# A change to a kernel

A Trainium2 kernel in raw Bass. Each change is traced through the code before it is run; then its result is given, and at the end why.

## The inputs

From the reference program:

~~~python
kernel_name = 'mk_decoder_postln_d1_seqx_r8_b4ac10'
~~~

The reference program's inputs, by name, type and shape:

~~~text
x: float32 [32, 128, 128]
ctx_1024: float32 [32, 128, 128]
L0_attn_weight: float32 [2048, 128]
L0_xattn_Wq: float32 [128, 128]
L0_xattn_bq: float32 [128]
L0_xattn_Wk: float32 [128, 128]
L0_xattn_bk: float32 [128]
L0_xattn_Wv: float32 [128, 128]
L0_xattn_bv: float32 [128]
L0_xattn_Wo: float32 [128, 128]
L0_xattn_bo: float32 [128]
L0_ffn_wqkv: float32 [2, 128, 1536]
L0_ffn_q_scale: float32 [2, 64]
L0_ffn_k_scale: float32 [2, 64]
L0_ffn_wo: float32 [2, 512, 128]
L0_ffn_ln_g: float32 [2, 128]
L0_ffn_ln_b: float32 [2, 128]
L0_ffn_w1: float32 [2, 128, 682]
L0_ffn_b1: float32 [2, 682]
L0_ffn_w2: float32 [2, 341, 128]
L0_ffn_b2: float32 [2, 128]
~~~

## The kernel

This version passes the check below. Parts that the changes do not touch are left out, as marked.

~~~python
from contextlib import ExitStack
import numpy as np
import concourse.bass as bass
from concourse import mybir
F32 = mybir.dt.float32
BF16 = mybir.dt.bfloat16
ALU = mybir.AluOpType
ACT = mybir.ActivationFunctionType
AX = mybir.AxisListType
T = 128
D = 128
H = 16
HD = D // H
GH = 4
G = H // GH
LH = 8
LD = 64
INNER = LH * LD
HID = 341
FC = (114, 114, 113)
FO = (0, 114, 228)
WINDOW = 64
EPS = 1e-5
MASKED = -1e30
STEP = 16
MLP_LAG = 2 * STEP
LETTERS = ("ADMO", "BENP")
SKEW = {"S": 1, "C": 2, "A": 3, "D": 3, "M": 3, "O": 4, "B": 4, "E": 4, "N": 5, "P": 5}
Z_LAG = tuple(STEP * (SKEW[letter] - SKEW["S"]) for letter in "AB")
SETS = ((0, 3), (3, 3), (6, 3), (9, 3), (12, 3), (15, 1))
SET_UP = (2, 2, 2, 2, 2, 6)
C_ID = 0
C_HOT = C_ID + 128
C_ROW = C_HOT + GH
C_FIRST = C_ROW + GH
C_SHIFT = C_FIRST
C_MASKN = C_SHIFT + 128
C_BAND = C_MASKN + 256
C_OWN = C_BAND + 128
C_COS = C_OWN + GH * 128
C_SIN = C_COS + 2 * LD
C_END = C_SIN + 2 * LD
ORDER_TENSOR = (
    "ONOAAONABSPPBABPZSZBCSAAZCSDSCZSCBBSCSECSDDSSDCSDEEMCCECME")
ORDER_VECTOR = (
    "NNNONOAAAAAPBBBPSSABSBOSCCCDDCCDDCCBDSSSEDESESESSSSESESSDMPSMMCPCSMCCESC")
ORDER_SCALAR = (
    "KOAANBSAPBASZZBBCAAZSYCSSDZDSSBBDCDECEDDCEEDCCEEEM")
ORDER_GPSIMD = (
    "NNSBASAAAABABBBBDDCEEMPMSCO")
def shape_constants():
    c = np.zeros((128, C_END), np.float32)
    p = np.arange(128)
    c[:, C_ID:C_ID + 128] = np.eye(128)
    c[:, C_SHIFT:C_SHIFT + 128] = np.eye(128, k=1)
    i, j = p[:, None], p[None, :]
    allowed = (j <= i) & (j >= i - WINDOW)
    band = np.abs(i - j) <= WINDOW
    for half in range(2):
        rows = p % 64 + 64 * half
        c[:, C_MASKN + 128 * half:C_MASKN + 128 * half + 128] = np.where(allowed[rows], 0.0, MASKED)
        cols = slice(64 - 64 * half, 128 - 64 * half)
        c[:, C_BAND + 64 * half:C_BAND + 64 * half + 64] = np.where(band[rows][:, cols], 0.0, MASKED)
    c[:, C_HOT:C_HOT + GH] = p[:, None] % 32 == np.arange(GH)
    c[:, C_ROW:C_ROW + GH] = (p[:, None] // HD) % GH == np.arange(GH)
    for n in range(GH):
        c[:, C_OWN + 128 * n:C_OWN + 128 * (n + 1)] = (p // HD) % GH == n
    half = np.arange(0, LD, 2, dtype=np.float32)
    inv = np.float32(1.0) / np.float32(10000.0) ** (half / np.float32(LD))
    t = np.arange(T, dtype=np.float32)
    freq = t[:, None] * inv[None, :]
    freq = np.concatenate([freq, freq], axis=-1)
    base = (half + np.float32(0.4 * LD)) / np.float32(1.4 * LD)
    power = (t - T // 2) / np.float32(WINDOW // 2)
    scale = base[None, :] ** power[:, None]
    scale = np.concatenate([scale, scale], axis=-1)
    sign = np.where(np.arange(LD) < LD // 2, -1.0, 1.0).astype(np.float32)
# ... lines 78 to 82 left out
    return c
def again(v):
    return not (isinstance(v, int) and v == 0)
def behind(v, back):
    return not isinstance(v, int) or v > back
def weave(order, parts):
    for letter in order:
        if letter in parts:
            next(parts[letter], None)
    for letter, part in parts.items():
        assert next(part, "end") == "end", (letter, "has steps that the order does not place")
class Stage:
    pass
def decoder_kernel(nc, x, ctx_in, consts, w_heads, wqT, bq, wkT, bk, wvT, bv, woT, bo,
                   wqkv, q_scale, k_scale, wo, ln_g, ln_b, w1, b1, w2, b2, out):
    B = x.shape[0]
    LAST = 5
    x_rows = x.rearrange("b t d -> (b t) d")
    ctx_rows = ctx_in.rearrange("b t d -> (b t) d")
    out_rows = out.rearrange("b t d -> (b t) d")
    with ExitStack() as ctx:
        def sb(name, shape, dt=F32):
            return ctx.enter_context(nc.sbuf_tensor(name, shape, dt))
        def sem(name):
            return ctx.enter_context(nc.semaphore(name))
        con = sb("con", [128, C_END])
        ident = con[:, C_ID:C_ID + 128]
        shift_m = con[:, C_SHIFT:C_SHIFT + 128]
        head_rows = con[:, C_ROW:C_ROW + GH].unsqueeze(2).to_broadcast([128, GH, 128])
        own = con[:, C_OWN:C_OWN + GH * 128].rearrange("p (j c) -> p j c", j=GH)
        ident_b = sb("ident_b", [128, 128], BF16)
        mask_n = [sb(f"mask_n{half}", [128, GH, 128], BF16) for half in range(2)]
        mask_w = [sb(f"mask_w{half}", [128, GH, 64], BF16) for half in range(2)]
        hot_b = sb("hot_b", [128, GH, 128], BF16)
        half_neg = sb("half_neg", [128, H])
        warm = sb("warm", [128, 2])
        wz = sb("wz", [128, H * 128])
        wq_s, wk_s, wv_s, wo_s = (sb(n, [128, 128]) for n in ("wq_s", "wk_s", "wv_s", "wo_s"))
        bv_r, bo_r = (sb(n, [128, 128]) for n in ("bv_r", "bo_r"))
        bq_c, bk_c = (sb(n, [128, 1]) for n in ("bq_c", "bk_c"))
        wqkv_s = [sb(f"wqkv_s{l}", [128, 3 * INNER]) for l in range(2)]
        wo3_s = [sb(f"wo3_s{l}", [128, LH // 2, 128]) for l in range(2)]
        w1_r = [sb(f"w1_r{l}", [128, 2 * HID]) for l in range(2)]
# ... lines 126 to 141 left out
        prep_v = sem("prepared_by_vector")
# ... lines 143 to 145 left out
        def stage(name):
            s = Stage()
            s.ps = ctx.enter_context(nc.psum_tensor(f"{name}_ps", [128, 1024], F32))
            s.b0, s.b1 = s.ps[:, 0:512], s.ps[:, 512:1024]
            s.xT_psum = sem(f"{name}_xT_psum")
            s.xT_ready = sem(f"{name}_xT_ready")
            s.scores_n_psum = sem(f"{name}_scores_n_psum")
            s.max_done = sem(f"{name}_max_done")
            s.scores_t_psum = sem(f"{name}_scores_t_psum")
            s.exp_done = sem(f"{name}_exp_done")
            s.resid = sem(f"{name}_resid")
            return s
        def norm_signals(s, name):
            s.moments = sem(f"{name}_moments")
            s.rstd = sem(f"{name}_rstd")
            s.normed = sem(f"{name}_normed")
        def local_signals(s, name):
# ... lines 163 to 174 left out
            s.qT_ready = sem(f"{name}_qT_ready")
            s.kT_psum = sem(f"{name}_kT_psum")
            s.kT_ready = sem(f"{name}_kT_ready")
            s.bias_ready = sem(f"{name}_bias_ready")
            s.inverse = sem(f"{name}_inverse")
            s.weights = sem(f"{name}_weights")
            s.eT_psum = sem(f"{name}_eT_psum")
            s.eT_ready = sem(f"{name}_eT_ready")
            s.av_psum = sem(f"{name}_av_psum")
            s.oT_ready = sem(f"{name}_oT_ready")
            s.proj_psum = sem(f"{name}_proj_psum")
            s.mid_done = sem(f"{name}_mid_done")
            s.mid_bias = sem(f"{name}_mid_bias")
            s.mid_moments = sem(f"{name}_mid_moments")
            s.mid_rstd = sem(f"{name}_mid_rstd")
            s.shifted_psum = sem(f"{name}_shifted_psum")
            s.hT_psum = sem(f"{name}_hT_psum")
            s.hT_ready = sem(f"{name}_hT_ready")
            s.hnorm = sem(f"{name}_hnorm")
            s.mlp_in_psum = sem(f"{name}_mlp_in_psum")
            s.gelu_done = sem(f"{name}_gelu_done")
            s.hid_done = sem(f"{name}_hid_done")
            s.mlp_psum = sem(f"{name}_mlp_psum")
        SELF, CROSS = stage("self"), stage("cross")
        LOC = [stage("local0"), stage("local1")]
        norm_signals(SELF, "self")
        norm_signals(CROSS, "cross")
        norm_signals(LOC[1], "local1")
        for l in range(2):
            local_signals(LOC[l], f"local{l}")
        SELF.z_psum = sem("self_z_psum")
# ... lines 206 to 227 left out
        LOC[0].kept = sem("local0_kept")
        LOC[1].base_bias = sem("local1_base_bias")
# ... lines 230 to 261 left out
        for l, s in enumerate(LOC):
# ... lines 263 to 270 left out
            s.sq = sb(f"{n}_sq", [128, 2, LH, LD])
            s.cosp = sb(f"{n}_cosp", [128, 2, LH, LD])
            s.k_hat_t = s.cosp[:, 0, :, :].rearrange("p h d -> p (h d)")
            s.q_hat = s.cosp[:, 1, :, :].rearrange("p h d -> p (h d)")
            s.sinp = sb(f"{n}_sinp", [128, 2, LH, LD])
            s.v = sb(f"{n}_v", [128, LH, LD])
            s.kT = sb(f"{n}_kT", [128, LH // 2, 128])
            s.qT = sb(f"{n}_qT", [128, LH // 2, 128])
            s.m = sb(f"{n}_m", [128, 2, LH // 2])
            s.bias = sb(f"{n}_bias", [128, 2, LH // 2])
            s.den = sb(f"{n}_den", [128, 2, LH // 2])
            s.rd = sb(f"{n}_rd", [128, 2, LH // 2])
            s.e = sb(f"{n}_e", [128, 2, LH // 2, 128])
            s.eT = sb(f"{n}_eT", [128, 2, LH // 2, 128])
            s.oT = sb(f"{n}_oT", [128, LH // 2, 128])
            s.mid = sb(f"{n}_mid", [128, 128])
            s.midb = sb(f"{n}_midb", [128, 128])
            s.hn = sb(f"{n}_hn", [128, 128])
            s.hT = sb(f"{n}_hT", [128, 128])
            s.gate = sb(f"{n}_gate", [128, 3, 128])
            s.hid = s.gate
            s.base = sb(f"{n}_base", [128, 128])
        LOC[0].keep = sb("local0_keep", [128, 128])
        LOC[1].out = sb("local1_out", [128, 128])
        block = ctx.enter_context(nc.Block())
        def loop(eng, iteration, prepare_local, before):
            fill = LAST + 1
            for n in range(fill):
                if n == before:
                    prepare_local()
                iteration(STEP * n)
            if B > fill:
                with eng.Fori(STEP * fill, STEP * B, STEP) as i:
                    iteration(i)
            for n in range(max(B, fill), B + LAST):
                iteration(STEP * n)
        def at(i, skew):
            if isinstance(i, int):
                v = i - STEP * skew
                return v if 0 <= v < STEP * B else None
            return i - STEP * skew if skew else i
        def lent(v):
            return min(v + MLP_LAG + STEP, STEP * B) if isinstance(v, int) else v + MLP_LAG + STEP
        def sample_rows(a, v):
            if isinstance(v, int):
                return a[v * (T // STEP):v * (T // STEP) + T, :]
            return a.rearrange("(b t) d -> b t d", t=T)[bass.ds(v // STEP, 1), :, :].rearrange("b t d -> (b t) d")
        SETUP = [
# ... lines 319 to 323 left out
        SETUP_LOCAL = []
# ... lines 325 to 330 left out
                (w2_s[l][0:FC[0], 0:2, :], w2[l][0:2 * FC[0], :].rearrange("(c p) n -> p c n", p=FC[0])),
                (w2_s[l][0:FC[2], 2, :], w2[l][2 * FC[0]:HID, :]),
            ]
            for half in range(2):
                for c in range(3):
                    lo = half * HID + FO[c]
                    SETUP_LOCAL.append((b1_r[l][0:FC[c], 3 * half + c:3 * half + c + 1],
                                        b1[l][lo:lo + FC[c]].rearrange("(p a) -> p a", a=1)))
            for k, s in enumerate((k_scale, q_scale)):
                SETUP_LOCAL.append((scale_r[l][:, k, :], s[l].partition_broadcast(128)))
                for a in range(2):
                    SETUP_LOCAL.append((scale_x[l][:, k, 32 * a:32 * a + 32],
                                        s[l][32 * (1 - a):32 * (1 - a) + 32].partition_broadcast(128)))
        LOADED = 16 * len(SETUP)
        LOCAL_LOADED = 16 * len(SETUP_LOCAL)
        PREP_V_FIXED = 8
        PREP_V_LOCAL = 14
        PREP_V_BIAS = 22
        N_PREP_P = 5
        def stages(eng, order, prepare_local, self_stage, cross_stage, attention_head, attention_tail, mlp_head, mlp_tail, self_values=None, gelu_table=None, exp_table=None):
            def iteration(i):
                parts = {}
                if at(i, SKEW["S"]) is not None:
                    parts["S"] = self_stage(at(i, SKEW["S"]))
                    if self_values is not None:
                        parts["Z"] = self_values(at(i, SKEW["S"]))
                if at(i, SKEW["C"]) is not None:
                    parts["C"] = cross_stage(at(i, SKEW["C"]))
                for l in range(2):
                    for letter, part in zip(LETTERS[l], (attention_head, attention_tail, mlp_head, mlp_tail)):
                        v = at(i, SKEW[letter])
                        if v is not None:
                            parts[letter] = part(l, v)
                if gelu_table is not None and (at(i, SKEW["O"]) is not None or at(i, SKEW["P"]) is not None):
                    parts["K"] = gelu_table()
                    parts["Y"] = exp_table()
                weave(order, parts)
            loop(eng, iteration, prepare_local, 3)
        @block.sync
        def _(sp):
            def prepare():
                for tile, source in SETUP:
                    sp.dma_start(tile, source).then_inc(loaded, 16)
            def prepare_local():
                for tile, source in SETUP_LOCAL:
                    sp.dma_start(tile, source).then_inc(local_loaded, 16)
            def iteration(i):
                v = at(i, 0)
                if v is not None:
                    if again(v):
                        sp.wait_ge(SELF.x_copied, v)
                    sp.dma_start(SELF.xin[:, :], sample_rows(x_rows, v)).then_inc(SELF.x_loaded, 16)
                    if not again(v):
                        sp.dma_start(con[:, 0:C_FIRST], consts[:, 0:C_FIRST]).then_inc(first_loaded, 16)
                        prepare()
                v = at(i, 1)
                if v is not None:
                    if again(v):
                        sp.wait_ge(CROSS.cT_psum, v)
                    sp.dma_start(CROSS.cin[:, :], sample_rows(ctx_rows, v)).then_inc(CROSS.c_loaded, 16)
                v = at(i, 5)
                if v is not None:
                    sp.wait_ge(LOC[1].normed, v + STEP)
                    sp.dma_start(sample_rows(out_rows, v), LOC[1].out[:, :]).then_inc(stored, 16)
            loop(nc.sync, iteration, prepare_local, 2)
            sp.wait_ge(stored, STEP * B)
        @block.tensor
        def _(pe):
            pe.wait_ge(first_loaded, 16)
            pe.wait_ge(prep_v, PREP_V_FIXED)
            def prepare_local():
                pe.wait_ge(local_loaded, LOCAL_LOADED)
                pe.wait_ge(SELF.z_ready, min(Z_LAG[0], STEP * B))
                for l in range(2):
                    for half in range(2):
                        for c in range(3):
                            lo = half * HID + FO[c]
                            last = nc.tensor.matmul(LOC[l].b0[0:FC[c], 3 * half + c:3 * half + c + 1],
                                                    w1_r[l][:, lo:lo + FC[c]], lb_c[l][:, :], start=True, stop=True)
                last.then_inc(prep_mm, 1)
                pe.wait_ge(prep_v, PREP_V_BIAS)
            def scores_bank(s, g):
                return s.odd if g % 2 else s.even
            def mask_band(s, pair, done):
                for g in pair:
                    r = 64 * (g % 2)
                    cells = scores_bank(s, g).rearrange("p (j t) -> p j t", j=GH)
                    for half in range(2):
                        last = nc.tensor.matmul(cells[64 * half:64 * half + 64, :, 64 - 64 * half:128 - 64 * half],
                                                ident_b[r:r + 64, r:r + 64], mask_w[half][r:r + 64, :, :],
                                                start=False, stop=True, skip_group_check=True)
                    last.then_inc(done, 4)
            def mask_local(s):
                for a, bank in enumerate((s.b0, s.b1)):
                    rows = slice(64 * a, 64 * a + 64)
                    for half in range(2):
                        last = nc.tensor.matmul(bank[64 * half:64 * half + 64, :], ident_b[rows, rows], mask_n[half][rows, :, :],
                                         start=False, stop=True, skip_group_check=True)
                    last.then_inc(s.scores_n_psum, 8)
            def head_scores(s, pair):
                for j in range(GH):
                    for g in pair:
                        rows = slice(32 * g, 32 * g + 32)
                        last = nc.tensor.matmul(scores_bank(s, g)[:, 128 * j:128 * j + 128], s.qmb[rows, j, :], s.kb[rows, :],
                                                start=(j == 0), stop=(j == GH - 1 and not s.windowed), skip_group_check=True)
                        if j == GH - 1 and not s.windowed:
                            last.then_inc(s.scores_n_psum, 4)
                if s.windowed:
                    mask_band(s, pair, s.scores_n_psum)
# ... lines 440 to 498 left out
            def self_values(v):
                s = SELF
                for g in range(G):
# ... lines 502 to 513 left out
                    nc.tensor.matmul(LOC[l].b1 if g % 2 else LOC[l].b0, s.kT[:, :], wz[:, 512 * g:512 * g + 512],
                                     start=True, stop=True).then_inc(s.z_psum, 4)
                    yield
            def cross_stage(v):
# ... lines 518 to 529 left out
                pe.wait_ge(s.xT_ready, v + STEP)
                nc.tensor.matmul(s.b0[:, 0:128], wk_s[:, :], s.xT[:, 0:128], start=True, stop=True).then_inc(s.k_psum, STEP)
                nc.tensor.matmul(s.b1[:, 0:128], wq_s[:, :], s.xT[:, 128:256], start=True, stop=True)
                nc.tensor.matmul(s.b1[:, 128:256], s.xT[:, 0:128], wv_s[:, :], start=True, stop=True).then_inc(s.qv_psum, STEP)
                yield
                yield from core16(s, v)
# ... lines 536 to 553 left out
            def z_gone(l, v, g):
                w = v + Z_LAG[l]
                if not isinstance(v, int) or w < STEP * B:
                    pe.wait_ge(SELF.z_ready, w + 4 * g + 4)
            def attention_head(l, v):
# ... lines 559 to 562 left out
                if again(v):
                    pe.wait_ge(s.mid_done, v)
                nc.tensor.transpose(s.b1[:, 0:128], s.x[:, :], ident).then_inc(s.xT_psum, STEP)
                yield
# ... lines 567 to 590 left out
            def attention_tail(l, v):
# ... lines 592 to 607 left out
                pe.wait_ge(s.eT_ready, v + STEP)
                for p in range(LH // 2):
                    for a in range(2):
                        last = nc.tensor.matmul(s.b0[64 * a:64 * a + 64, 128 * p:128 * p + 128], s.v[:, 2 * p + a, :],
                                                s.eT[:, a, p, :], start=True, stop=True)
                last.then_inc(s.av_psum, STEP)
                yield
                pe.wait_ge(s.oT_ready, v + STEP)
                for p in range(LH // 2):
                    last = nc.tensor.matmul(s.b1[:, 0:128], s.oT[:, p, :], wo3_s[l][:, p, :],
                                            start=(p == 0), stop=(p == LH // 2 - 1))
                last.then_inc(s.proj_psum, STEP)
                yield
            def mlp_head(l, v):
                s = LOC[l]
                pe.wait_ge(s.mid_done, v + STEP)
                if l == 0:
                    pe.wait_ge(SELF.acc, lent(v))
                else:
                    pe.wait_ge(CROSS.resid, lent(v))
                nc.tensor.matmul(s.m0[:, 0:64], shift_m, s.mid[:, 64:128], start=True, stop=True)\
                    .then_inc(s.shifted_psum, STEP)
                yield
                pe.wait_ge(s.hnorm, v + STEP)
                nc.tensor.transpose(s.m1[:, 0:128], s.hn[:, :], ident).then_inc(s.hT_psum, STEP)
                yield
            def mlp_tail(l, v):
                s = LOC[l]
                pe.wait_ge(s.hT_ready, v + STEP)
                for c in range(3):
                    lo = HID + FO[c]
                    last = nc.tensor.matmul(s.m0[0:FC[c], 128 * c:128 * c + 128], w1_s[l][:, lo:lo + FC[c]],
                                            s.hT[:, :], start=True, stop=True)
                last.then_inc(s.mlp_in_psum, 8)
                yield
                for c in range(3):
                    last = nc.tensor.matmul(s.m1[0:FC[c], 128 * c:128 * c + 128], w1_s[l][:, FO[c]:FO[c] + FC[c]],
                                            s.hT[:, :], start=True, stop=True)
                last.then_inc(s.mlp_in_psum, 8)
                yield
                pe.wait_ge(s.hid_done, v + STEP)
                for c in range(3):
                    last = nc.tensor.matmul(s.m0[:, 0:128], s.hid[0:FC[c], c, :], w2_s[l][0:FC[c], c, :],
                                            start=(c == 0), stop=(c == 2))
                last.then_inc(s.mlp_psum, STEP)
                yield
# ... lines 654 to 656 left out
        def _(act):
            for g in range(G):
                act.dma_start(wz[:, 512 * g:512 * g + 512], w_heads[:, 512 * g:512 * g + 512]).then_inc(wz_loaded[g], 16)
            act.wait_ge(prep_v, PREP_V_FIXED)
            nc.scalar.activation(warm[:, 0:1], SELF.z[:, 0, 128:129], ACT.Exp)
            def prepare_local():
                act.wait_ge(prep_v, PREP_V_BIAS)
            def shifts(s, v):
                act.wait_ge(s.neg_psum, v + STEP)
                nc.scalar.activation(s.negT[:, :], s.even.bitcast(BF16)[:, 0:128], ACT.Copy).then_inc(s.neg_ready, STEP)
            def exps(s, v, k):
                g = s.pairs[k // 2][k % 2]
                act.wait_ge(s.scores_t_psum, v + 4 * k + 4)
                nc.scalar.activation(s.e[:, GH * g:GH * g + GH, :], (s.odd if g % 2 else s.even).rearrange("p (j t) -> p j t", j=GH),
                                     ACT.Exp, scale=1.0 / float(np.sqrt(HD))).then_inc(s.exp_done, 4)
            def self_stage(v):
                s = SELF
# ... lines 674 to 685 left out
            def self_values(v):
                s = SELF
                for g in range(G):
                    bank = LOC[g // 2].b1 if g % 2 else LOC[g // 2].b0
                    act.wait_ge(s.z_psum, v + 4 * g + 4)
                    nc.scalar.activation(s.z[:, GH * g:GH * g + GH, 0:128], bank.rearrange("p (j n) -> p j n", j=GH), ACT.Copy)\
                        .then_inc(s.z_ready, 4)
                    yield
# ... lines 694 to 750 left out
            def mlp_head(l, v):
                s = LOC[l]
                act.wait_ge(s.hT_psum, v + STEP)
                nc.scalar.activation(s.hT[:, :], s.m1[:, 0:128], ACT.Copy).then_inc(s.hT_ready, STEP)
                yield
            def mlp_tail(l, v):
                s = LOC[l]
                act.wait_ge(s.mlp_in_psum, v + 8)
                for c in range(3):
                    last = nc.scalar.activation(s.gate[0:FC[c], c, :], s.m0[0:FC[c], 128 * c:128 * c + 128], ACT.Gelu,
                                                bias=b1_s[l][0:FC[c], 3 + c:4 + c])
                last.then_inc(s.gelu_done, STEP)
                yield
            def gelu_table():
                nc.scalar.activation(warm[:, 1:2], warm[:, 0:1], ACT.Gelu)
                yield
            def exp_table():
                nc.scalar.activation(warm[:, 1:2], warm[:, 0:1], ACT.Exp)
                yield
            stages(nc.scalar, ORDER_SCALAR, prepare_local, self_stage, cross_stage, attention_head, attention_tail, mlp_head, mlp_tail,
                   self_values=self_values, gelu_table=gelu_table, exp_table=exp_table)
        @block.vector
        def _(dve):
            nc.vector.memset(SELF.z[:, :, 128:129], 1.0).then_inc(prep_v, 1)
            for s in (SELF, CROSS):
                nc.vector.memset(s.neg[:, :], 0.0).then_inc(prep_v, 1)
            nc.vector.memset(CROSS.vm[:, :], 0.0).then_inc(prep_v, 1)
            for s in LOC:
                nc.vector.memset(s.xT[64:128, 0:1], 0.0).then_inc(prep_v, 1)
                nc.vector.memset(s.ss[:, :, 1:2], 1e-24).then_inc(prep_v, 1)
            dve.wait_ge(loaded, LOADED)
            dve.wait_ge(prep_p, 1)
            def prepare_local():
                dve.wait_ge(prep_v, PREP_V_FIXED)
                dve.wait_ge(local_loaded, LOCAL_LOADED)
                for l in range(2):
                    nc.vector.tensor_scalar(w1_s[l][:, :], w1_r[l][:, :], lg_c[l][:, :], None, ALU.mult).then_inc(prep_v, 1)
                for l in range(2):
                    nc.vector.tensor_tensor(cos_t[l][:, :, :], scale_r[l][:, :, :],
                                            con[:, C_COS:C_COS + 2 * LD].rearrange("p (a d) -> p a d", a=2), ALU.mult)\
                        .then_inc(prep_v, 1)
                    nc.vector.tensor_tensor(sin_t[l][:, :, :], scale_x[l][:, :, :],
                                            con[:, C_SIN:C_SIN + 2 * LD].rearrange("p (a d) -> p a d", a=2), ALU.mult)\
                        .then_inc(prep_v, 1)
                dve.wait_ge(prep_mm, 1)
                for l in range(2):
                    for c0, c1, f in ((0, 2, FC[0]), (2, 3, FC[2]), (3, 5, FC[0]), (5, 6, FC[2])):
                        nc.vector.tensor_tensor(b1_s[l][0:f, c0:c1], LOC[l].b0[0:f, c0:c1], b1_r[l][0:f, c0:c1], ALU.add)\
                            .then_inc(prep_v, 1)
            def head_max(s, v, k):
                g = s.pairs[k // 2][k % 2]
                dve.wait_ge(s.scores_n_psum, v + 4 * k + 4)
                nc.vector.tensor_reduce(s.neg[:, 32 * g:32 * g + GH],
                                        (s.odd if g % 2 else s.even).rearrange("p (j t) -> p j t", j=GH), AX.X, ALU.max,
                                        negate=True).then_inc(s.max_done, 4)
            def moments(s, v):
                dve.wait_ge(s.resid, v + STEP)
                nc.vector.bn_stats(s.st[:, 0, :], s.r[:, :]).then_inc(s.moments, 8)
                yield
                dve.wait_ge(s.moments, v + 8)
                nc.vector.bn_aggr(s.mv[:, :], s.st[:, 0, :]).then_inc(s.moments, 4)
                dve.wait_ge(s.moments, v + 12)
                nc.vector.tensor_scalar(s.ve[:, :], s.mv[:, 1:2], EPS, None, ALU.add).then_inc(s.moments, 4)
            def normalise(s, v, out):
                dve.wait_ge(s.rstd, v + STEP)
                nc.vector.tensor_scalar(out, s.r[:, :], s.mv[:, 0:1], s.rs[:, :], ALU.subtract, ALU.mult)\
                    .then_inc(s.normed, STEP)
            def self_stage(v):
# ... lines 819 to 822 left out
                for n, (h0, hn) in enumerate(SETS):
                    bank = (s.b0 if n % 2 else s.b1)[:, 0:129 * hn].rearrange("p (j n) -> p j n", n=129)
                    dve.wait_ge(s.av_psum, v + (STEP if n == 5 else 2 * n + 2))
                    nc.vector.reciprocal(s.rd[:, h0:h0 + hn].unsqueeze(2), bank[:, :, 128:129]).then_inc(s.rden, SET_UP[n])
                    yield
                    dve.wait_ge(s.rden, v + (STEP if n == 5 else 2 * n + 2))
                    for j in range(hn):
# ... lines 830 to 836 left out
                        else:
                            nc.vector.scalar_tensor_tensor(out=s.y[:, h % 2, :], in0=bank[:, j, 0:128], scalar=s.rd[:, h:h + 1],
                                                           in1=before, op0=ALU.mult, op1=ALU.add).then_inc(s.acc, 1)
                    yield
                dve.wait_ge(s.acc, v + STEP)
                nc.vector.tensor_tensor(s.r[:, :], s.y[:, 0, :], s.y[:, 1, :], ALU.add).then_inc(s.resid, STEP)
                yield from moments(s, v)
                yield
# ... lines 845 to 849 left out
            def cross_stage(v):
# ... lines 851 to 853 left out
                nc.vector.scalar_tensor_tensor(out=s.qmb[:, :, :], in0=query, scalar=bq_c[:, :], in1=head_rows,
                                               op0=ALU.add, op1=ALU.mult).then_inc(s.low, STEP)
                yield
                cells = s.vm[:, :].rearrange("p (j r) -> p j r", r=136)[:, :, 0:128].rearrange("p j (g x) -> p j g x", g=G)
                nc.vector.tensor_tensor(cells[:, :, :, 0:HD], s.b1[:, 128:256].rearrange("p (g j d) -> p j g d", g=G, j=GH),
                                        bv_r[:, :].rearrange("p (g j d) -> p j g d", g=G, j=GH), ALU.add).then_inc(s.v_own, STEP)
                yield
                nc.vector.scalar_tensor_tensor(out=s.qm[:, :, :], in0=query, scalar=bq_c[:, :], in1=head_rows,
                                               op0=ALU.add, op1=ALU.mult).then_inc(s.q_wide, STEP)
                yield
                for g in range(G):
# ... lines 865 to 870 left out
                dve.wait_ge(s.av_psum, v + STEP)
                nc.vector.tensor_tensor(s.o[:, :], s.b0[:, 0:128], s.o[:, :], ALU.mult).then_inc(s.o_ready, STEP)
                yield
                dve.wait_ge(s.proj_psum, v + STEP)
                dve.wait_ge(s.x_bias, v + STEP)
                nc.vector.tensor_tensor(s.r[:, :], s.b1[:, 0:128], s.xb[:, :], ALU.add).then_inc(s.resid, STEP)
                yield from moments(s, v)
                yield
                if again(v):
                    dve.wait_ge(LOC[0].kept, v)
                    dve.wait_ge(LOC[0].mid_done, v)
                normalise(s, v, LOC[0].x[:, :])
                yield
            def attention_head(l, v):
                s = LOC[l]
                for a, bank in enumerate((s.b0, s.b1)):
# ... lines 887 to 893 left out
                    nc.vector.tensor_tensor(
                        s.sinp[:, a, :, :].rearrange("p h (u d) -> p h u d", u=2), halves[:, :, ::-1, :],
                        sin_t[l][:, a, :].rearrange("p (u d) -> p u d", u=2).unsqueeze(1).to_broadcast([128, LH, 2, LD // 2]),
                        ALU.mult).then_inc(s.turned, 4)
                    yield
                    nc.vector.tensor_reduce(s.ss[:, LH * a:LH * a + LH, 0:1], s.sq[:, a, :, :], AX.X, ALU.add)\
# ... lines 900 to 904 left out
            def attention_tail(l, v):
                s = LOC[l]
                for a, bank in enumerate((s.b0, s.b1)):
                    dve.wait_ge(s.scores_n_psum, v + 8 * a + 8)
                    nc.vector.tensor_reduce(s.m[:, a, :], bank.rearrange("p (c t) -> p c t", c=LH // 2), AX.X, ALU.max, negate=True)\
                        .then_inc(s.max_done, 8)
                    yield
                    dve.wait_ge(s.max_done, v + 8 * a + 8)
                    dve.wait_ge(s.rnorm_q, v + STEP)
                    nc.vector.tensor_tensor(s.bias[:, a, :], s.m[:, a, :], s.rq[:, a, :], ALU.mult).then_inc(s.bias_ready, 8)
                    yield
                for a in range(2):
                    dve.wait_ge(s.exp_done, v + 8 * a + 8)
                    nc.vector.reciprocal(s.rd[:, a, :], s.den[:, a, :]).then_inc(s.inverse, 8)
                    yield
                dve.wait_ge(s.proj_psum, v + STEP)
                if again(v):
                    dve.wait_ge(s.hnorm, v)
                    dve.wait_ge(s.mid_bias, v)
                nc.vector.tensor_tensor(s.mid[:, :], s.b1[:, 0:128], s.x[:, :], ALU.add).then_inc(s.mid_done, STEP)
                yield
            def mlp_head(l, v):
                s = LOC[l]
                dve.wait_ge(s.mid_done, v + STEP)
                nc.vector.bn_stats(s.st[:, 0, :], s.mid[:, 0:64]).then_inc(s.mid_moments, 4)
                yield
                dve.wait_ge(s.shifted_psum, v + STEP)
                nc.vector.bn_stats(s.st[:, 1, :], s.m0[:, 0:64]).then_inc(s.mid_moments, 4)
                yield
                dve.wait_ge(s.mid_moments, v + 8)
                nc.vector.bn_aggr(s.mv2[:, :], s.st[:, :, :].rearrange("p a b -> p (a b)")).then_inc(s.mid_moments, 4)
                dve.wait_ge(s.mid_moments, v + 12)
                nc.vector.tensor_scalar(s.ve2[:, :], s.mv2[:, 1:2], EPS, None, ALU.add).then_inc(s.mid_moments, 4)
                yield
                dve.wait_ge(s.mid_rstd, v + STEP)
                nc.vector.tensor_scalar(s.hn[:, 0:64], s.mid[:, 0:64], s.mv2[:, 0:1], s.rs2[:, :],
                                        ALU.subtract, ALU.mult).then_inc(s.hnorm, 8)
                nc.vector.tensor_scalar(s.hn[:, 64:128], s.m0[:, 0:64], s.mv2[:, 0:1], s.rs2[:, :],
                                        ALU.subtract, ALU.mult).then_inc(s.hnorm, 8)
                yield
            def mlp_tail(l, v):
                s = LOC[l]
                dve.wait_ge(s.mlp_in_psum, v + STEP)
                dve.wait_ge(s.gelu_done, v + STEP)
                for c in range(3):
                    last = nc.vector.scalar_tensor_tensor(
                        out=s.hid[0:FC[c], c, :], in0=s.m1[0:FC[c], 128 * c:128 * c + 128], scalar=b1_s[l][0:FC[c], c:c + 1],
                        in1=s.gate[0:FC[c], c, :], op0=ALU.add, op1=ALU.mult)
                last.then_inc(s.hid_done, STEP)
                yield
                dve.wait_ge(s.mlp_psum, v + STEP)
                dve.wait_ge(s.mid_bias, v + STEP)
                if l == 0:
                    if again(v):
                        dve.wait_ge(LOC[1].mid_done, v)
                    nc.vector.tensor_tensor(LOC[1].x[:, :], s.m0[:, 0:128], s.midb[:, :], ALU.add).then_inc(s.resid, STEP)
                    yield
                else:
                    nc.vector.tensor_tensor(s.r[:, :], s.m0[:, 0:128], s.midb[:, :], ALU.add).then_inc(s.resid, STEP)
                    yield from moments(s, v)
                    yield
                    if again(v):
                        dve.wait_ge(stored, v)
                    normalise(s, v, s.out[:, :])
                yield
            stages(nc.vector, ORDER_VECTOR, prepare_local, self_stage, cross_stage, attention_head, attention_tail, mlp_head, mlp_tail)
        @block.gpsimd
        def _(pool):
            nc.gpsimd.memset(half_neg[:, :], -0.5).then_inc(prep_p, 1)
            def copy(out, in_):
                return nc.gpsimd.tensor_scalar(out, in_, 1.0, 0.0, ALU.mult, ALU.add)
            def first_constants():
                pool.wait_ge(first_loaded, 16)
                copy(ident_b[:, :], ident).then_inc(made_first, 1)
                copy(hot_b[:, :, :], con[:, C_HOT:C_HOT + GH].unsqueeze(2).to_broadcast([128, GH, 128])).then_inc(made_first, 1)
            def other_constants():
                pool.wait_ge(loaded, LOADED)
                for tiles, at_, width in ((mask_n, C_MASKN, 128), (mask_w, C_BAND, 64)):
                    for half, tile in enumerate(tiles):
                        lo = at_ + width * half
                        copy(tile[:, :, :], con[:, lo:lo + width].unsqueeze(1).to_broadcast([128, GH, width])).then_inc(prep_p, 1)
            def prepare_local():
                pool.wait_ge(local_loaded, LOCAL_LOADED)
                pool.wait_ge(prep_v, PREP_V_LOCAL)
            def inverse_root(s, v, moments_done, ve, out, done):
                pool.wait_ge(moments_done, v + STEP)
                nc.gpsimd.tensor_tensor(out, ve[:, :], half_neg[:, 0:1], ALU.pow).then_inc(done, STEP)
            def self_stage(v):
                s = SELF
# ... lines 994 to 1008 left out
            def cross_stage(v):
                s = CROSS
                pool.wait_ge(SELF.normed, v + STEP)
                if again(v):
                    pool.wait_ge(s.resid, v)
                nc.gpsimd.tensor_tensor(s.xb[:, :], s.x[:, :], bo_r[:, :], ALU.add).then_inc(s.x_bias, STEP)
                yield
                inverse_root(s, v, s.moments, s.ve, s.rs[:, :], s.rstd)
                yield
            def attention_head(l, v):
# ... lines 1019 to 1024 left out
                else:
                    pool.wait_ge(LOC[0].kept, v + STEP)
                    if again(v):
                        pool.wait_ge(s.mid_bias, v)
                    nc.gpsimd.tensor_tensor(s.base[:, :], LOC[0].keep[:, :], b2_r[l][:, :], ALU.add).then_inc(s.base_bias, STEP)
                yield
                def inverse_norm(a, done):
                    heads = slice(LH * a, LH * a + LH)
                    pool.wait_ge(s.square_sum, v + 8 * a + 8)
                    nc.gpsimd.tensor_tensor(s.rn[:, heads], s.sc[:, heads], half_neg[:, 0:LH], ALU.pow).then_inc(done, STEP)
                    yield
                pool.wait_ge(s.turned, v + 8)
                nc.gpsimd.tensor_tensor(s.cosp[:, 0, :, :], s.cosp[:, 0, :, :], s.sinp[:, 0, :, :], ALU.add).then_inc(s.k_roped, STEP)
                yield
                yield from inverse_norm(0, s.rnorm_k)
                pool.wait_ge(s.turned, v + STEP)
                nc.gpsimd.tensor_tensor(s.cosp[:, 1, :, :], s.cosp[:, 1, :, :], s.sinp[:, 1, :, :], ALU.add).then_inc(s.q_roped, STEP)
                yield
                pool.wait_ge(s.k_roped, v + STEP)
                pool.wait_ge(s.rnorm_k, v + STEP)
                nc.gpsimd.tensor_tensor(s.cosp[:, 0, :, :], s.cosp[:, 0, :, :],
                                        s.rn[:, 0:LH].unsqueeze(2).to_broadcast([128, LH, LD]), ALU.mult).then_inc(s.k_hat, STEP)
                yield
                yield from inverse_norm(1, s.rnorm_q)
            def attention_tail(l, v):
                s = LOC[l]
                for a in range(2):
                    pool.wait_ge(s.inverse, v + 8 * a + 8)
                    nc.gpsimd.tensor_tensor(s.e[:, a, :, :], s.e[:, a, :, :],
                                            s.rd[:, a, :].unsqueeze(2).to_broadcast([128, LH // 2, 128]), ALU.mult)\
                        .then_inc(s.weights, 8)
                    yield
            def mlp_head(l, v):
                s = LOC[l]
                pool.wait_ge(s.mid_done, v + STEP)
                addend = b2_r[l] if l == 0 else s.base
                if l == 1:
                    pool.wait_ge(s.base_bias, v + STEP)
                nc.gpsimd.tensor_tensor(s.midb[:, :], s.mid[:, :], addend[:, :], ALU.add).then_inc(s.mid_bias, STEP)
                yield
                inverse_root(s, v, s.mid_moments, s.ve2, s.rs2[:, :], s.mid_rstd)
                yield
            def mlp_tail(l, v):
                s = LOC[l]
                if l == 1:
                    inverse_root(s, v, s.moments, s.ve, s.rs[:, :], s.rstd)
                yield
            stages(nc.gpsimd, ORDER_GPSIMD, prepare_local, self_stage, cross_stage, attention_head, attention_tail, mlp_head, mlp_tail)
def kernel(**inputs):
    import numpy as _np
    import concourse.bacc as _bacc
    from concourse import mybir as _mybir
    from concourse.bass_utils import run_bass_kernel_spmd as _run
    a = {k: _np.ascontiguousarray(v) for k, v in inputs.items()}
# ... lines 1079 to 1090 left out
    args = [nc.dram_tensor(n, t.shape, _mybir.dt.from_np(t.dtype), kind="ExternalInput").ap()
            for n, t in arrays.items()]
    args.append(nc.dram_tensor("out", a["x"].shape, _mybir.dt.float32, kind="ExternalOutput").ap())
# ... lines 1094 to 1097 left out
~~~

## The check

Each version is built for the chip and then run in the instruction-level simulator with its race detector on. The run must end, and the outputs must be finite and agree with the reference within bounds. A version can fail by a data race, a semaphore race, a deadlock, NaN or inf, wrong values, a read of memory that it has not written, or a refusal by the build. The simulator fills memory that was never written with NaN and refuses most reads of bytes that still belong to an earlier tile.

## Change 1, to the kernel above

~~~diff
--- before.py
+++ after.py
@@ -33,17 +33,16 @@
 C_HOT = C_ID + 128
 C_ROW = C_HOT + GH
 C_FIRST = C_ROW + GH
-C_SHIFT = C_FIRST
-C_MASKN = C_SHIFT + 128
+C_MASKN = C_FIRST
 C_BAND = C_MASKN + 256
 C_OWN = C_BAND + 128
 C_COS = C_OWN + GH * 128
 C_SIN = C_COS + 2 * LD
 C_END = C_SIN + 2 * LD
 ORDER_TENSOR = (
-    "ONOAAONABSPPBABPZSZBCSAAZCSDSCZSCBBSCSECSDDSSDCSDEEMCCECME")
+    "OOAAONABSPPBABPZSZBCSAAZCSDSCZSCBBSCSECSDDSSDCSDEECCECME")
 ORDER_VECTOR = (
-    "NNNONOAAAAAPBBBPSSABSBOSCCCDDCCDDCCBDSSSEDESESESSSSESESSDMPSMMCPCSMCCESC")
+    "NNONOAAAAAPBBBPSSABSBOSCCCDDCCDDCCBDSSSEDESESESSSSESESSDPSMMCPCSMCCESC")
 ORDER_SCALAR = (
     "KOAANBSAPBASZZBBCAAZSYCSSDZDSSBBDCDECEDDCEEDCCEEEM")
 ORDER_GPSIMD = (
@@ -52,7 +51,6 @@
     c = np.zeros((128, C_END), np.float32)
     p = np.arange(128)
     c[:, C_ID:C_ID + 128] = np.eye(128)
-    c[:, C_SHIFT:C_SHIFT + 128] = np.eye(128, k=1)
     i, j = p[:, None], p[None, :]
     allowed = (j <= i) & (j >= i - WINDOW)
     band = np.abs(i - j) <= WINDOW
@@ -107,7 +105,6 @@
             return ctx.enter_context(nc.semaphore(name))
         con = sb("con", [128, C_END])
         ident = con[:, C_ID:C_ID + 128]
-        shift_m = con[:, C_SHIFT:C_SHIFT + 128]
         head_rows = con[:, C_ROW:C_ROW + GH].unsqueeze(2).to_broadcast([128, GH, 128])
         own = con[:, C_OWN:C_OWN + GH * 128].rearrange("p (j c) -> p j c", j=GH)
         ident_b = sb("ident_b", [128, 128], BF16)
@@ -187,7 +184,8 @@
             s.mid_bias = sem(f"{name}_mid_bias")
             s.mid_moments = sem(f"{name}_mid_moments")
             s.mid_rstd = sem(f"{name}_mid_rstd")
-            s.shifted_psum = sem(f"{name}_shifted_psum")
+            s.shifted = sem(f"{name}_shifted")
+            s.shifted_end = sem(f"{name}_shifted_end")
             s.hT_psum = sem(f"{name}_hT_psum")
             s.hT_ready = sem(f"{name}_hT_ready")
             s.hnorm = sem(f"{name}_hnorm")
@@ -283,7 +281,8 @@
             s.e = sb(f"{n}_e", [128, 2, LH // 2, 128])
             s.eT = sb(f"{n}_eT", [128, 2, LH // 2, 128])
             s.oT = sb(f"{n}_oT", [128, LH // 2, 128])
-            s.mid = sb(f"{n}_mid", [128, 128])
+            s.mid = sb(f"{n}_mid", [128, 3, 64])
+            s.halves = s.mid[:, 0::2, :]
             s.midb = sb(f"{n}_midb", [128, 128])
             s.hn = sb(f"{n}_hn", [128, 128])
             s.hT = sb(f"{n}_hT", [128, 128])
@@ -343,9 +342,9 @@
                                         s[l][32 * (1 - a):32 * (1 - a) + 32].partition_broadcast(128)))
         LOADED = 16 * len(SETUP)
         LOCAL_LOADED = 16 * len(SETUP_LOCAL)
-        PREP_V_FIXED = 8
-        PREP_V_LOCAL = 14
-        PREP_V_BIAS = 22
+        PREP_V_FIXED = 10
+        PREP_V_LOCAL = 16
+        PREP_V_BIAS = 24
         N_PREP_P = 5
         def stages(eng, order, prepare_local, self_stage, cross_stage, attention_head, attention_tail, mlp_head, mlp_tail, self_values=None, gelu_table=None, exp_table=None):
             def iteration(i):
@@ -374,7 +373,19 @@
             def prepare_local():
                 for tile, source in SETUP_LOCAL:
                     sp.dma_start(tile, source).then_inc(local_loaded, 16)
+            def shift_tokens(l, v):
+                s = LOC[l]
+                if not again(v):
+                    sp.wait_ge(prep_v, PREP_V_FIXED)
+                sp.wait_ge(s.mid_done, v + STEP)
+                if again(v):
+                    sp.wait_ge(s.hnorm, v)
+                sp.dma_start(s.mid[1:113, 1, :], s.mid[0:112, 2, :]).then_inc(s.shifted, 16)
+                sp.dma_start(s.mid[113:128, 1, :], s.mid[112:127, 2, :]).then_inc(s.shifted_end, 16)
             def iteration(i):
+                v = at(i, 5)
+                if v is not None:
+                    shift_tokens(1, v)
                 v = at(i, 0)
                 if v is not None:
                     if again(v):
@@ -392,6 +403,9 @@
                 if v is not None:
                     sp.wait_ge(LOC[1].normed, v + STEP)
                     sp.dma_start(sample_rows(out_rows, v), LOC[1].out[:, :]).then_inc(stored, 16)
+                v = at(i, 3)
+                if v is not None:
+                    shift_tokens(0, v)
             loop(nc.sync, iteration, prepare_local, 2)
             sp.wait_ge(stored, STEP * B)
         @block.tensor
@@ -620,14 +634,10 @@
                 yield
             def mlp_head(l, v):
                 s = LOC[l]
-                pe.wait_ge(s.mid_done, v + STEP)
                 if l == 0:
                     pe.wait_ge(SELF.acc, lent(v))
                 else:
                     pe.wait_ge(CROSS.resid, lent(v))
-                nc.tensor.matmul(s.m0[:, 0:64], shift_m, s.mid[:, 64:128], start=True, stop=True)\
-                    .then_inc(s.shifted_psum, STEP)
-                yield
                 pe.wait_ge(s.hnorm, v + STEP)
                 nc.tensor.transpose(s.m1[:, 0:128], s.hn[:, :], ident).then_inc(s.hT_psum, STEP)
                 yield
@@ -777,6 +787,7 @@
             nc.vector.memset(CROSS.vm[:, :], 0.0).then_inc(prep_v, 1)
             for s in LOC:
                 nc.vector.memset(s.xT[64:128, 0:1], 0.0).then_inc(prep_v, 1)
+                nc.vector.memset(s.mid[0:1, 1, :], 0.0).then_inc(prep_v, 1)
                 nc.vector.memset(s.ss[:, :, 1:2], 1e-24).then_inc(prep_v, 1)
             dve.wait_ge(loaded, LOADED)
             dve.wait_ge(prep_p, 1)
@@ -921,26 +932,24 @@
                 if again(v):
                     dve.wait_ge(s.hnorm, v)
                     dve.wait_ge(s.mid_bias, v)
-                nc.vector.tensor_tensor(s.mid[:, :], s.b1[:, 0:128], s.x[:, :], ALU.add).then_inc(s.mid_done, STEP)
+                nc.vector.tensor_tensor(s.halves, s.b1[:, 0:128].rearrange("p (u d) -> p u d", u=2),
+                                        s.x[:, :].rearrange("p (u d) -> p u d", u=2), ALU.add).then_inc(s.mid_done, STEP)
                 yield
             def mlp_head(l, v):
                 s = LOC[l]
                 dve.wait_ge(s.mid_done, v + STEP)
-                nc.vector.bn_stats(s.st[:, 0, :], s.mid[:, 0:64]).then_inc(s.mid_moments, 4)
-                yield
-                dve.wait_ge(s.shifted_psum, v + STEP)
-                nc.vector.bn_stats(s.st[:, 1, :], s.m0[:, 0:64]).then_inc(s.mid_moments, 4)
+                dve.wait_ge(s.shifted, v + STEP)
+                dve.wait_ge(s.shifted_end, v + STEP)
+                nc.vector.bn_stats(s.st[:, 0, :], s.mid[:, 0:2, :].rearrange("p u d -> p (u d)")).then_inc(s.mid_moments, 8)
                 yield
                 dve.wait_ge(s.mid_moments, v + 8)
-                nc.vector.bn_aggr(s.mv2[:, :], s.st[:, :, :].rearrange("p a b -> p (a b)")).then_inc(s.mid_moments, 4)
+                nc.vector.bn_aggr(s.mv2[:, :], s.st[:, 0, :]).then_inc(s.mid_moments, 4)
                 dve.wait_ge(s.mid_moments, v + 12)
                 nc.vector.tensor_scalar(s.ve2[:, :], s.mv2[:, 1:2], EPS, None, ALU.add).then_inc(s.mid_moments, 4)
                 yield
                 dve.wait_ge(s.mid_rstd, v + STEP)
-                nc.vector.tensor_scalar(s.hn[:, 0:64], s.mid[:, 0:64], s.mv2[:, 0:1], s.rs2[:, :],
-                                        ALU.subtract, ALU.mult).then_inc(s.hnorm, 8)
-                nc.vector.tensor_scalar(s.hn[:, 64:128], s.m0[:, 0:64], s.mv2[:, 0:1], s.rs2[:, :],
-                                        ALU.subtract, ALU.mult).then_inc(s.hnorm, 8)
+                nc.vector.tensor_scalar(s.hn[:, :], s.mid[:, 0:2, :].rearrange("p u d -> p (u d)"), s.mv2[:, 0:1], s.rs2[:, :],
+                                        ALU.subtract, ALU.mult).then_inc(s.hnorm, STEP)
                 yield
             def mlp_tail(l, v):
                 s = LOC[l]
@@ -1060,7 +1069,8 @@
                 addend = b2_r[l] if l == 0 else s.base
                 if l == 1:
                     pool.wait_ge(s.base_bias, v + STEP)
-                nc.gpsimd.tensor_tensor(s.midb[:, :], s.mid[:, :], addend[:, :], ALU.add).then_inc(s.mid_bias, STEP)
+                nc.gpsimd.tensor_tensor(s.midb[:, :].rearrange("p (u d) -> p u d", u=2), s.halves,
+                                        addend[:, :].rearrange("p (u d) -> p u d", u=2), ALU.add).then_inc(s.mid_bias, STEP)
                 yield
                 inverse_root(s, v, s.mid_moments, s.ve2, s.rs2[:, :], s.mid_rstd)
                 yield
~~~

### Trace

1. Hunks in order.
- Constants: `C_SHIFT` goes and `C_MASKN = C_FIRST`, so later columns move down 128.
- `ORDER_TENSOR` loses one N and one M; `ORDER_VECTOR` loses one N and one M.
- `shape_constants` and `shift_m`: the shift matrix is dropped.
- Semaphores: `shifted_psum` is replaced by `shifted` and `shifted_end`.
- `s.mid` becomes [128, 3, 64] with the view `s.halves = s.mid[:, 0::2, :]`.
- The `PREP_V_*` counts rise by 2.
- SP gains `shift_tokens`, called for l=1 at the head of the iteration and for l=0 at its end.
- PE `mlp_head` loses its `mid_done` wait, its matmul into `m0` and one yield.
- DVE gains two memsets, and its `mid` write and `mlp_head` are rewritten.
- Pool's `midb` add reads `s.halves`.

2. Constants. Each offset is defined from the previous one, and `C_MASKN` to `C_END` keep their widths. SP still loads `con[:, 0:C_FIRST]` first. The printed users of `shift_m` are gone. The loads in `SETUP` are partly left out, so their column range cannot be checked here.

3. Preparation counts. The memsets are z (1), two neg (2), vm (1) and three for each of two locals (6), which makes 10. Two `w1_s` and four cos/sin operations bring 16, and eight bias adds bring 24. These match 10, 16 and 24.

4. Yield counts. PE `mlp_head` now has one yield; the new tensor order has one N (`OOAAONAB`) and one M (`ECME`). DVE `mlp_head` has three: stats, then aggr plus ve, then hn. The vector order has N three times (`NNON`) and M three times (`SMMCPCSM`). `weave` is satisfied. DVE `mlp_tail` for l=1 has four: hid; r with bn_stats; aggr with ve; normalise. P occurs four times.

5. Operands. `s.mid[:, 0::2, :]` selects slots 0 and 2. The add into it uses [128, 2, 64] views of `b1` and `x`, with one PSUM input. Slots 0:2 are contiguous, so the flattening gives 128 columns. bn_stats over 128 columns into `st[:, 0, :]` is the same shape as in `moments`. The DMAs are SBUF to SBUF, float32, with 112 and 15 partitions; the partition is dim 0 on both sides, as the Trainium skill requires of DMA patterns.

6. Who fills slot 1? Row 0 comes from the memset, rows 1..112 from the first DMA and rows 113..127 from the second. Row 0 is read after `dve.wait_ge(prep_v, PREP_V_FIXED)` in `prepare_local`, which runs before iteration 3, the first to use M. Each DMA has its own semaphore and DVE waits on both for `v + STEP`, so the full 16 per transfer is awaited. That is what the Trainium skill asks before data are used. No unwritten read here.

7. Could the next sample overwrite slot 2 while a DMA reads it? The next `mid` write waits `hnorm` ≥ v. `hnorm` follows the stats, which follow both shift semaphores. Pool's read is covered by `mid_bias`. This is ordered. Slot 1 is rewritten only after `sp.wait_ge(s.hnorm, v)`, by which time hn has finished reading it.

8. PSUM. The removed matmul was the only reader of `mid` on PE, and `m0` is next written in `mlp_tail`. PE keeps the `lent(v)` waits in `mlp_head`, and `m1` is written after `hnorm`. Dropping `mid_done` loses nothing, since `hnorm` implies it.

9. Now the SP order, as one in-order stream. In iteration n it runs: `shift_tokens(1, at 5)`, the x load, the context load, then for at 5 `sp.wait_ge(LOC[1].normed, v + STEP)` and the store, then `shift_tokens(0, at 3)`.
- n=3: at 5 is None, at 3 is 0. SP issues local0's shift once D has raised `mid_done` to 16. DVE's M passes with `shifted` at 16.
- n=4: at 5 is None again, at 3 is 16. `shifted` reaches 32.

10. n=5. at 5 gives v=0 and at 3 gives v=32. The first shift, l=1 with v=0, needs `LOC[1].mid_done` ≥ 16. That came from E at skew 4, in DVE's iteration 4, so it can issue. Next SP reaches the wait `LOC[1].normed` ≥ 16. Who raises it? `normalise(s, v, s.out)` does, in the fourth step of P on DVE, for sample 0 in iteration 5.

11. Where is that step in DVE's order? The tail of `ORDER_VECTOR` is `...SSDPSMMCPCSMCCESC`. After the seventh D (`mid_done` of local0) comes the third P (aggr and ve), then S, then the first M, the second M, C, and only then the fourth P. The first M now begins with `dve.wait_ge(s.shifted, v + STEP)`: for v=32, `LOC[0].shifted` ≥ 48.

12. Who raises `LOC[0].shifted` from 32 to 48? Only SP's `shift_tokens(0, 32)`, which stands after the `normed` wait and the store in the same SP iteration. So SP waits for DVE's fourth P, and DVE stands at the first M, which needs SP's later DMA. Could another instruction release either? `normed` of LOC[1] has only the DVE `normalise`; `shifted` of LOC[0] has only that DMA. DVE issues in order, so the fourth P cannot pass the first M. The cycle is closed.

13. Does it depend on B? It needs at(5·16, 3) = 32 < 16·B, so B ≥ 3. `x` is [32, 128, 128], so B is 32; the kernel has a steady `Fori` for B > 6, and any larger batch meets the cycle at n=5 in the unrolled fill. In the old code the shift came from PE, which did not stand behind the store.

14. The opposite call, l=1, is harmless: its `mid_done` comes from the previous iteration and it is placed at the head, before DVE's N steps need it.

15. Weighing. Memory ordering, counts and shapes close. The one fault is the SP/DVE cycle at n=5, which does not depend on timing. The run is expected to stop with SP at `LOC[1].normed` ≥ 16 and DVE at `LOC[0].shifted` ≥ 48: a deadlock.

Verdict before the run: it deadlocks (chance of passing: 4 in 100).

### Result

The version deadlocked.

~~~text
DeadlockException: Deadlock detected!
simulate(): machine quiescent with 5 timeline(s) still parked — deadlock:
  Core 0: DVE waits for SP, SP waits for DVE.
  The program has branches, so an instruction said to be still to come may never run.
  Core 0: DVE is stuck at I-4080 (EventSemaphore, just before kernel.py:943): local0_shifted (Sem176) is 32 and must be >= 48. SP I-138 (DMACopy, kernel.py:383) would add 16, but comes 2 instructions after I-135, where SP is stuck; 4 more instructions would add to it.
  Core 0: SP is stuck at I-135 (DMACopy, kernel.py:405): local1_normed (Sem148) is 0 and must be >= 16. DVE I-4089 (TensorScalarPtr, kernel.py:827) would add 16, but comes 9 instructions after I-4080, where DVE is stuck; 6 more instructions would add to it.
  Core 0: ACT is stuck at I-2951 (EventSemaphore, just before kernel.py:764): local0_hT_psum (Sem178) is 32 and must be >= 48. PE I-1406 (Matmult, kernel.py:642) would add 16, but comes 3 instructions after I-1402, where PE is stuck; 4 more instructions would add to it.
  Core 0: PL is stuck at I-5097 (EventSemaphore, just before kernel.py:1000): local0_mid_moments (Sem174) is 32 and must be >= 48. DVE I-4081 (BNStats, kernel.py:943) would add 8, but comes 1 instruction after I-4080, where DVE is stuck; 14 more instructions would add to it.
  Core 0: PE is stuck at I-1402 (EventSemaphore, just before kernel.py:565): cross_o_ready (Sem245) is 48 and must be >= 64. DVE I-4092 (TensorTensor, kernel.py:883) would add 16, but comes 11 instructions after I-4080, where DVE is stuck; 3 more instructions would add to it.
~~~

## Trying a fix

Step 12 found this cycle. DVE I-4080 holds local0_shifted at 32 and needs 48; SP I-138 would add 16, but stands behind I-135, where local1_normed is 0 and must be 16. The call `shift_tokens(0, v)` after the store is the fault; it has to be issued before that wait.

~~~diff
--- before.py
+++ after.py
@@ -400,11 +400,11 @@
                         sp.wait_ge(CROSS.cT_psum, v)
                     sp.dma_start(CROSS.cin[:, :], sample_rows(ctx_rows, v)).then_inc(CROSS.c_loaded, 16)
+                v = at(i, 3)
+                if v is not None:
+                    shift_tokens(0, v)
                 v = at(i, 5)
                 if v is not None:
                     sp.wait_ge(LOC[1].normed, v + STEP)
                     sp.dma_start(sample_rows(out_rows, v), LOC[1].out[:, :]).then_inc(stored, 16)
-                v = at(i, 3)
-                if v is not None:
-                    shift_tokens(0, v)
             loop(nc.sync, iteration, prepare_local, 2)
             sp.wait_ge(stored, STEP * B)
~~~

The seventh D raises local0's `mid_done` before DVE's first M and fourth P, so SP can issue the shift, then wait for `normed`. The store is now behind `mid_done`, but DVE asks for it only as `stored` >= v, one iteration later. Both loads keep their places and no count changes. With PE's shift matmul gone, `hn` reuse rests on `mlp_in_psum`, awaited by O before M and by P after N. A hidden race in left-out lines is the main remaining risk. Chance of passing: 88 in 100.

The patched version passed the check.

The run confirms that SP and DVE complete the iterations with the new order, though the patched version was not run on a chip. The patch cures the fault and keeps both shift DMAs. It does not hold the store back further: where both run, DVE's fourth P, which releases the store, already follows the seventh D, which releases the shift.

## Why change 1 failed

The deciding rule is a circular wait between two in-order streams; it comes from the code and the message. Before the change PE made the shifted half with a matmul, and PE did not stand behind the store's wait for `normed`. DVE's first M waited only for `mid_done`, and its second M waited for `shifted_psum` from PE, so neither needed the store to be issued first. A chip would hang too (not run): the Trainium skill's hang page lists unsatisfiable semaphore waits as a cause of hangs.

The trace in hindsight. The forecast was right. Steps 9 to 12 decided it; 11 placed the fourth P after the first M, and 12 closed the cycle. Step 11 is inexact in one point: the first M begins with the wait for `mid_done`, which the seventh D has already raised, and the wait for `shifted` comes next; the cycle is the same. The failing run agrees with step 13's B ≥ 3, since DVE did reach the wait for 48. Step 2 left the `SETUP` columns open because those lines are left out; the patched version keeps the new columns and passes. The pass also bears out the memory ordering that step 15 called closed, and no second fault showed.

To carry over. When work moves to another engine, compare the in-order streams of that engine and of the consumer, within an iteration and across iterations: the moved work must not stand behind a wait whose release depends, directly or through other engines, on an instruction that itself needs that work.
